# A change to a kernel

A Trainium2 kernel in raw Bass. Each change is traced through the code before it is run; then its result is given, and at the end why.

## The inputs

The reference program's inputs, by name, type and shape:

~~~text
L0_attn_x: float32 [32, 256, 128]
L0_attn_w_qkv: float32 [384, 128]
L0_attn_b_qkv: float32 [384]
L0_attn_w1_write: float32 [64, 128]
L0_attn_w2_write: float32 [64, 128]
L0_attn_w1_read: float32 [64, 128]
L0_attn_w2_read: float32 [64, 128]
L0_attn_w_out: float32 [128, 128]
L0_attn_b_out: float32 [128]
L0_attn_decay_logits: float32 [16]
L0_attn_bias_scale: float32 [16]
L0_ffn_Wg: float32 [128, 8]
L0_ffn_W1: float32 [8, 128, 256]
L0_ffn_W2: float32 [8, 128, 256]
L0_ffn_W3: float32 [8, 256, 128]
L0_c: float32 [32, 128]
L0_wmod: float32 [128, 768]
~~~

## The kernel

This version passes the check below. Parts that the changes do not touch are left out, as marked.

~~~python
import concourse.bass as bass
from concourse import mybir
from contextlib import ExitStack
fp32 = mybir.dt.float32
f32r = mybir.dt.float32r
bf16 = mybir.dt.bfloat16
i32 = mybir.dt.int32
u32 = mybir.dt.uint32
ALU = mybir.AluOpType
ACT = mybir.ActivationFunctionType
AX = mybir.AxisListType
P = 128
NB, T, D = 32, 256, 128
H, DH, PD = 16, 8, 4
NT = T // P
E, HF = 8, 256
NS, NM, NR = 6, 14, 6
COMP_K = ((0, 3, 0), (3, 2, 1), (5, 1, 2))
COMP_Q = ((0, 3, 0), (3, 2, 0), (5, 1, 0))
CAP = NB * T + P
ROW = D + 2
TILES = 136
RING = 8
XROWS = E * CAP + 8 * P
YROWS = 2 * NB * T + 16 * P
NV = NM + NR
RAW0 = NS * NM
TOP = NS * NV
SCALE = float(DH) ** -0.5
EPS = 1e-5
MASK = -1e30
class Signal:
    def __init__(self, sem, per):
        self.sem, self.per = sem, per
def wait(eng, signal, batch, k=None):
    value = batch * signal.per + (signal.per if k is None else k)
    if not isinstance(value, int) or value > 0:
        eng.wait_ge(signal.sem, value)
# ... lines 39 to 52 stand in the diff
    return slice(start, start + count) if isinstance(start, int) else bass.ds(start, count)
def one(batch):
    return span(batch, 1)
def live(batch):
    return not isinstance(batch, int) or 0 <= batch < NB
def before(n, b):
    bank, m = JOBS[n][3], n
    while True:
        m -= 1
        if m < 0:
            m, b = len(JOBS) - 1, b - 1
        if JOBS[m][3] == bank and live(b + JOBS[m][2]):
            return JOBS[m][1], b + JOBS[m][2]
        if isinstance(b, int) and b < -5:
            return None
def iterations(engine, body):
    for b in range(-4, 4):
        body(b, b % 2)
    with engine.Fori(2, NB // 2 - 2) as i:
        body(i * 2, 0)
        body(i * 2 + 1, 1)
# ... lines 74 to 80 stand in the diff
        def sb(stack, name, shape, dt=fp32):
            return stack.enter_context(nc.sbuf_tensor(name, shape, dt))
        held = []
        def sem(name):
            held.append(nc.alloc_semaphore(name=name))
            return held[-1]
        def release(mark):
            with nc.Block() as block:
                @block.gpsimd
                def _(pool):
                    nc.clear_and_free_semaphores(held[mark:])
            del held[mark:]
        def signal(name, per=1):
            return Signal(sem(name), per)
        x_all = sb(whole, "x_all", [P, NB * NT * D])
        run = sb(whole, "run", [P, E], bf16)
        onesb = sb(whole, "onesb", [P, P], bf16)
        ecol = sb(whole, "ecol", [P, E])
        tile_no = sb(whole, "tile_no", [1, TILES])
        pads = sb(whole, "pads", [P, 16, ROW])
        xg = nc.dram_tensor("xg", (XROWS, ROW), fp32).ap()
        yab = nc.dram_tensor("yab", (YROWS, D), fp32).ap()
        kq_rows = [nc.dram_tensor(f"kq_rows{n}", (2, TOP, H, T), bf16).ap() for n in range(2)]
        mod_rows = nc.dram_tensor("mod_rows", (NB, 3 * D), fp32).ap()
        mod = sb(whole, "mod", [P, 6, NB])
        ident = sb(whole, "ident", [P, P])
        mod_stored, zeros_stored = sem("mod_stored"), sem("zeros_stored")
        attention = whole.enter_context(ExitStack())
        a = lambda name, shape, dt=fp32: sb(attention, name, shape, dt)
        w_proj = a("w_proj", [P, 640])
        w_outT = a("w_outT", [P, P])
# ... lines 112 to 132 left out
def setup(nc, stack, sem, sb, v):
    x, mod, ident = v["x"], v["mod"], v["ident"]
    w_proj, decay = v["w_proj"], v["decay"]
    with stack:
# ... lines 137 to 165 left out
        with nc.Block() as block:
# ... lines 167 to 177 left out
            def _(pool):
# ... lines 179 to 217 left out
                for n in range(2):
                    for kq, half in ((0, 1), (1, 0)):
                        main = v["kq_rows"][n][kq, 0:RAW0].rearrange("(s r) h t -> r h s t", s=NS)[DH:NM]
# ... lines 221 to 331 left out
def attend(nc, whole, stack, sb, sem, signal, v):
# ... lines 333 to 337 left out
    with stack.enter_context(ExitStack()):
# ... lines 339 to 360 left out
        st1 = a("st1", [P, NT, 6]); mv1 = a("mv1", [P, NT, 2]); ve1 = a("ve1", [P, NT]); rs1 = a("rs1", [P, NT])
        st2 = a("st2", [P, NT, 6]); mv2 = a("mv2", [P, NT, 2]); ve2 = a("ve2", [P, NT]); rs2 = a("rs2", [P, NT])
        xhat = a("xhat", [P, NT, D])
# ... lines 364 to 375 left out
        attnT = a("attnT", [P, T])
# ... lines 377 to 391 left out
        ready = {j: signal("ready_" + j) for _, j, _, _ in JOBS}
        used = {j: signal("used_" + j) for _, j, _, _ in JOBS}
        sp_settled, dve_settled, pool_settled, init = sem("sp_settled"), sem("dve_settled"), sem("pool_settled"), sem("init")
        stats, var, rstd, normed = signal("stats", 2), signal("var"), signal("rstd"), signal("normed")
        stats2, var2, rstd2, normed2 = signal("stats2", 2), signal("var2"), signal("rstd2"), signal("normed2")
        norm_step, norm_step2 = signal("norm_step", 2), signal("norm_step2", 3)
# ... lines 398 to 403 left out
        rows_loaded = [signal(f"rows_loaded{n}", 48) for n in range(2)]
        pre_ready, maxed = signal("pre_ready", 8), signal("maxed", 8)
# ... lines 406 to 428 left out
        with nc.Block() as block:
            @block.sync
            def _(sp):
                def hold(signal, batch, k=None):
                    wait(sp, signal, batch, k)
                    settle(sp, sp_settled)
                def mod_rows(jb, par):
                    hold(staged, jb - 2)
                    sp.dma_start(mod_row[par][:].rearrange("p m d -> p (m d)"),
                                 v["mod_rows"][one(jb), 0:2 * D].broadcast_to([P, 2 * D])).then_inc(mod_loaded[par].sem, 16)
                def slots(par, kq, rows):
                    if rows == "raw":
                        return kq_rows[par][kq, RAW0:TOP].rearrange("(s r) h t -> (r h) s t", s=NS)
                    main = kq_rows[par][kq, 0:RAW0].rearrange("(s r) h t -> r h s t", s=NS)
                    main = main[0:DH] if rows == "dims" else main[DH:NM]
                    return main.rearrange("r h s t -> (r h) s t")
                def spread(dst, parts, kq, done):
                    for s0, count, part in COMP_K if kq == 0 else COMP_Q:
                        src = parts[:, part:part + 1].broadcast_to([parts.shape[0], count, parts.shape[2]]) if kq == 0 else parts[:, 0:count]
                        sp.dma_start(dst[:, s0:s0 + count], src).then_inc(done, 16)
                def store_dims(jb, par):
                    hold(dim_low, jb)
                    for kq in range(2):
                        spread(slots(par, kq, "dims"), dim_part[:, :, kq], kq, dims_stored.sem)
                def store_lines(jb, par):
                    hold(line_low, jb)
                    for kq in range(2):
                        half = slice(kq * P, kq * P + P)
                        spread(slots(par, kq, "raw"), line_part[:, :, kq * T:(kq + 1) * T], kq, lines_stored.sem)
                        spread(slots(par, kq, "decayed")[:, :, half], line_part[:, :, 2 * T + kq * P:2 * T + (kq + 1) * P], kq, lines_stored.sem)
                def load_rows(jb, par, half):
                    heads = slice(8 * half, 8 * half + 8)
                    hold(dims_stored, jb)
                    hold(lines_stored, jb)
                    hold(sc_ready, jb - 2, 4 * half + 4)
                    hold(inc_ready, jb - 2, 4 * half + 4)
                    hold(pre_ready, jb - 2, 4 * half + 4)
                    done = rows_loaded[half].sem
                    sp.dma_start(KT[par][0:TOP, heads, :], kq_rows[par][0, :, heads, :]).then_inc(done, 16)
                    sp.dma_start(QF[par][0:RAW0, heads, :], kq_rows[par][1, 0:RAW0, heads, :]).then_inc(done, 16)
                    sp.dma_start(QI[par][RAW0:TOP, heads, :], kq_rows[par][1, RAW0:TOP, heads, :]).then_inc(done, 16)
                def load_peaks(jb, par, half):
                    hold(used[f"max{half}"], jb)
                    sp.dma_start(QF[par][TOP:TOP + 3, 8 * half:8 * half + 8, :], peakT[half][:]).then_inc(peak_loaded[half].sem, 16)
                def body(b, par):
                    if live(b + 1):
                        load_rows(b + 1, 1 - par, 1)
                    if live(b):
                        load_peaks(b, par, 1)
                    if live(b + 2):
                        store_lines(b + 2, par)
                        load_rows(b + 2, par, 0)
                    if live(b + 1):
                        load_peaks(b + 1, 1 - par, 0)
                    if live(b - 1):
                        mod_rows(b - 1, 1 - par)
                    if live(b + 3):
                        store_dims(b + 3, 1 - par)
                sp.wait_ge(v["mod_stored"], 16)
                sp.wait_ge(v["zeros_stored"], 16 * 4)
                sp.wait_ge(init, 2)
                iterations(sp, body)
            @block.tensor
            def _(pe):
                def incidences(b, par, p):
                    if p % 4 == 0:
                        wait(pe, rows_loaded[p // 4], b)
                    wait(pe, weighed, b, p)
                    for n in range(2):
                        h = 2 * p + n
                        for t in range(NT):
                            blk = slice(t * P, (t + 1) * P)
                            last = nc.tensor.matmul(inc[:, n, t, :], KT[par][:, h, blk], QI[par][:, h, blk],
                                                    start=True, stop=True)
                    last.then_inc(inc_ready.sem, 1)
                def scores(b, par, p):
                    wait(pe, exped, b, p)
                    if p % 4 == 0:
                        wait(pe, peak_loaded[p // 4], b)
                    for n in range(2):
                        h = 2 * p + n
                        nc.tensor.matmul(sc[:, n, 0:T], KT[par][:, h, 0:P], QF[par][:, h, :], start=True, stop=False)
                        nc.tensor.matmul(sc[:, n, T:3 * P], KT[par][:, h, P:T], QF[par][:, h, P:T], start=False, stop=False)
                        last = nc.tensor.matmul(diagonal(sc, n), causal[:], identb[:].unsqueeze(1).broadcast_to([P, 2, P]),
                                                start=False, stop=True)
                    last.then_inc(sc_ready.sem, 1)
                def prescores(b, par, p):
                    if p % 4 == 0:
                        wait(pe, rows_loaded[p // 4], b)
                    wait(pe, maxed, b, p)
                    for n in range(2):
                        h = 2 * p + n
                        nc.tensor.matmul(pre[:, n, 0:P], QF[par][0:TOP, h, 0:P], KT[par][0:TOP, h, 0:P], start=True, stop=False)
                        nc.tensor.matmul(pre[:, n, P:3 * P], QF[par][0:TOP, h, P:T], KT[par][0:TOP, h, :], start=False, stop=False)
                        last = nc.tensor.matmul(diagonal(pre, n), identb[:], causal[:].unsqueeze(1).broadcast_to([P, 2, P]),
                                                start=False, stop=True)
                    last.then_inc(pre_ready.sem, 1)
                def values_out(b, par, p):
                    if p == 0:
                        wait(pe, used["v"], b)
                    if p % 4 == 0:
# ... lines 530 to 539 left out
                def job(n, b, par):
# ... lines 541 to 547 left out
                    if name == "norm":
                        wait(pe, normed, jb)
                        for t in range(NT):
                            last = nc.tensor.transpose(B[:, t * P:(t + 1) * P], xhat[:, t, :], ident[:])
                    elif name == "kq":
                        wait(pe, used["norm"], jb)
# ... lines 554 to 556 left out
                    elif name[:-1] == "line" and name != "lineT":
                        t = int(name[-1])
                        wait(pe, used["norm"], jb)
                        nc.tensor.matmul(B[:, 64:256], hT[par][:, 1 + t * P:1 + (t + 1) * P], w_proj[:, 448:640], start=True, stop=True)
                        last = nc.tensor.matmul(B[:, 0:64], hT[par][:, t * P:(t + 1) * P], w_proj[:, 384:448], start=True, stop=True)
                    elif name == "lineT":
# ... lines 563 to 566 left out
                    elif name == "v":
                        wait(pe, used["norm"], jb)
# ... lines 569 to 583 left out
                    elif name == "attnT":
                        wait(pe, used["head1"], jb)
                        for t in range(NT):
                            last = nc.tensor.transpose(B[:, t * P:(t + 1) * P], attn[:, t, :], ident[:])
                    elif name == "out":
                        wait(pe, used["attnT"], jb)
                        last = nc.tensor.matmul(B[:, 0:T], w_outT[:], attnT[:], start=True, stop=True)
                    elif name == "res":
                        wait(pe, used["out"], jb)
                        for t in range(NT):
                            last = nc.tensor.transpose(B[:, t * P:(t + 1) * P], yT[:, t * P:(t + 1) * P], ident[:])
                    elif name == "norm2":
                        wait(pe, staged, jb)
                        for t in range(NT):
                            last = nc.tensor.transpose(B[:, t * P:(t + 1) * P], stage[par][:, t, 0, 0:D], ident[:])
                    elif name == "rank":
                        wait(pe, hot_added, jb)
                        wait(pe, run_added, jb - 1)
                        nc.tensor.matmul(B[:, 0:NT * E], trib[:], hot_sum[:].rearrange("p t e -> p (t e)"),
                                         start=True, stop=False)
                        nc.tensor.matmul(B[:, E:2 * E], onesb[:], hot_sum[:, 0, :], start=False, stop=False)
                        last = nc.tensor.matmul(B[:, 0:NT * E].rearrange("p (t e) -> p t e", t=NT), onesb[:],
                                                run[:].unsqueeze(1).broadcast_to([P, NT, E]), start=False, stop=True)
                    elif name == "route":
                        wait(pe, used["norm2"], jb)
                        for t in range(NT):
                            last = nc.tensor.matmul(B[:, t * E:(t + 1) * E], h2T[:, t * P:(t + 1) * P], v["wg_sb"][:],
                                                    start=True, stop=True)
                    last.then_inc(ready[name].sem, 1)
                def body(b, par):
                    for p in range(8):
                        if p == 0 and live(b) and not live(b - 1):
                            incidences(b, par, 0)
                        if live(b):
                            scores(b, par, p)
                        if p < 7 and live(b):
                            incidences(b, par, p + 1)
                        if p == 7 and live(b) and live(b + 1):
                            incidences(b + 1, 1 - par, 0)
                        small = [n for n, (slot, name, off, bk) in enumerate(JOBS) if slot == p]
                        for n in small[:1]:
# ... lines 625 to 631 stand in the diff
                            values_out(b, par, p - 1)
                        if p == 0 and live(b - 1):
                            values_out(b - 1, 1 - par, 7)
                        for n in small[2:]:
                            job(n, b, par)
                pe.wait_ge(init, 2)
                iterations(pe, body)
            @block.vector
            def _(dve):
                def body(b, par):
                    for p in range(8):
                        if p == 0 and live(b) and not live(b - 1):
                            weigh(b, 0)
                        if live(b):
                            wait(dve, sc_ready, b, p + 1)
                            wait(dve, weighed, b, p + 1)
                            diag = sc[:, :, 0:512].rearrange("p n (t k) -> p n t k", t=2)[:, :, :, 0:P]
                            nc.vector.tensor_tensor(diag, diag, tt[p % 2][:], ALU.add).then_inc(added.sem, 1)
                        if p < 7 and live(b):
                            weigh(b, p + 1)
                        if p == 7 and live(b) and live(b + 1):
                            weigh(b + 1, 0)
                        pb, pp = prescore(b, p)
                        if live(pb):
                            half, i = pp // 4, 2 * (pp % 4)
                            wait(dve, pre_ready, pb, pp + 1)
                            nc.vector.reduce_max(peak[half][:, i:i + 2, :],
                                                 pre[:, :, 0:3 * P].rearrange("p n (g k) -> p n g k", g=3), AX.X)\
                              .then_inc(maxed.sem, 1)
                            if pp % 4 == 3:
                                split_peaks(pb, half)
                        extras(b, par, p)
                def weigh(b, p):
                    wait(dve, inc_ready, b, p + 1)
                    wait(dve, added, b, p - 1)
                    nc.vector.tensor_tensor(
                        tt[p % 2][:], inc[:], decay[:, 2 * p:2 * p + 2, :].unsqueeze(2).broadcast_to([P, 2, NT, P]),
                        ALU.mult).then_inc(weighed.sem, 1)
                def split_peaks(jb, half):
                    wait(dve, maxed, jb, 4 * half + 4)
                    q = peak_q[:].rearrange("p t h -> p h t")
                    nc.vector.tensor_tensor(q, peak[half][:, :, 0:2], peak[half][:, :, 0:3:2], ALU.max).then_inc(peak_step.sem, 1)
                    wait(dve, peak_step, jb, 4 * half + 1)
                    wait(dve, ready[f"max{half}"], jb - 1)
                    part = peak_part[half]
                    nc.vector.tensor_scalar(part[:, :, 0, :], peak_q[:], -1.0, None, ALU.mult).then_inc(peak_step.sem, 1)
                    wait(dve, peak_step, jb, 4 * half + 2)
                    nc.vector.scalar_tensor_tensor(out=peak_rest[:, 0], in0=peak_q[:], scalar=-1.0, in1=part[:, :, 0, :],
                                                   op0=ALU.mult, op1=ALU.subtract).then_inc(peak_step.sem, 1)
                    wait(dve, peak_step, jb, 4 * half + 3)
                    nc.vector.tensor_copy(part[:, :, 1, :], peak_rest[:, 0]).then_inc(peak_step.sem, 1)
                    wait(dve, peak_step, jb, 4 * half + 4)
                    nc.vector.tensor_tensor(part[:, :, 2, :], peak_rest[:, 0], part[:, :, 1, :], ALU.subtract).then_inc(peak_split.sem, 1)
                def first_stats(jb):
                    wait(dve, normed, jb - 1)
                    settle(dve, dve_settled)
                    for t in range(NT):
                        nc.vector.bn_stats(st1[:, t, :], x_all[:, span(jb * T + t * D, D)]).then_inc(stats.sem, 1)
                    wait(dve, stats, jb, 2)
                    wait(dve, rstd, jb - 1)
                    settle(dve, dve_settled)
                    for t in range(NT):
# ... lines 694 to 700 stand in the diff
                        wait(dve, used["route"], jb)
                        settle(dve, dve_settled)
                        for t in range(NT):
                            last = nc.vector.max(top[:, t, :], lg[:, t, :])
                        last.then_inc(route_step.sem, 1)
                        wait(dve, route_step, jb, 1)
                        settle(dve, dve_settled)
                        for t in range(NT):
                            last = nc.vector.max_index(topi[:, t, :], top[:, t, :], lg[:, t, :])
                        last.then_inc(route_step.sem, 1)
                        wait(dve, gap_exp, jb - 1)
                        nc.vector.tensor_tensor(gap[:], top[:, :, 1], top[:, :, 0], ALU.subtract).then_inc(gapped.sem, 1)
                        wait(dve, route_step, jb, 2)
                        nc.vector.tensor_copy(topf[:], topi[:]).then_inc(route_step.sem, 1)
                    if p == 1 and live(b - 1):
                        heads_norm(b - 1, 1)
                    if p == 1 and live(b - 3):
                        jb = b - 3
                        wait(dve, route_step, jb, 3)
                        nc.vector.tensor_tensor(
                            hot[:], v["iota8"][:].unsqueeze(1).unsqueeze(1).broadcast_to([P, NT, 2, E]),
                            topf[:, :, 0:2].unsqueeze(3).broadcast_to([P, NT, 2, E]), ALU.is_equal)\
                          .then_inc(route_step.sem, 1)
                        wait(dve, route_step, jb, 4)
                        wait(dve, run_added, jb - 1)
                        wait(dve, ready["rank"], jb - 1)
                        nc.vector.tensor_tensor(hot_sum[:], hot[:, :, 0, :], hot[:, :, 1, :], ALU.add)\
                          .then_inc(hot_added.sem, 1)
                    if p == 3 and live(b - 3):
                        jb, mine = b - 3, stage[1 - par]
                        wait(dve, ready["rank"], jb)
                        B = bank[BANK["rank"]]
                        nc.vector.tensor_tensor(slot_at[:], B[:, 0:NT * E].rearrange("p (t e) -> p t e", t=NT),
                                                v["ebase"][:].unsqueeze(1).broadcast_to([P, NT, E]), ALU.add)\
                          .then_inc(used["rank"].sem, 1)
                        wait(dve, hot_added, jb)
                        nc.vector.tensor_tensor(run[:], run[:], hot_sum[:, 0, :], ALU.add).then_inc(route_step.sem, 1)
                        wait(dve, used["rank"], jb)
                        nc.vector.tensor_tensor(slot_pick[:], hot[:],
                                                slot_at[:].unsqueeze(2).broadcast_to([P, NT, 2, E]), ALU.mult)\
                          .then_inc(route_step.sem, 1)
                        wait(dve, route_step, jb, 5)
                        nc.vector.tensor_tensor(run[:], run[:], hot_sum[:, 1, :], ALU.add).then_inc(run_added.sem, 1)
                        wait(dve, route_step, jb, 6)
                        nc.vector.reduce_sum(slot_f[:].rearrange("p t k -> p (t k)"),
                                             slot_pick[:].rearrange("p t k e -> p (t k) e"), AX.X)\
                          .then_inc(route_step.sem, 1)
                        wait(dve, gap_exp, jb)
                        nc.vector.tensor_scalar(eg1[:], egap[:], 1.0, None, ALU.add).then_inc(route_step.sem, 1)
                        wait(dve, route_step, jb, 7)
                        wait(dve, scattered, jb - 1)
                        nc.vector.tensor_copy(slot_i[:], slot_f[:]).then_inc(slots_ready.sem, 1)
                        wait(dve, route_step, jb, 8)
                        nc.vector.reciprocal(mine[:, :, 0, D + 1], eg1[:]).then_inc(route_step.sem, 1)
                        wait(dve, route_step, jb, 9)
                        nc.vector.tensor_tensor(mine[:, :, 1, D + 1], mine[:, :, 0, D + 1], egap[:], ALU.mult)\
                          .then_inc(probs.sem, 1)
                    if p == 6 and live(b):
                        heads_norm(b, 0)
                    if p == 6 and live(b - 1):
                        jb = b - 1
                        wait(dve, ready["res"], jb)
                        xs = x_all[:, span(jb * T, T)]
                        nc.vector.tensor_tensor(xs, bank[BANK["res"]][:, 0:T], xs, ALU.add).then_inc(used["res"].sem, 1)
                        wait(dve, used["res"], jb)
                        wait(dve, normed2, jb - 1)
                        settle(dve, dve_settled)
                        for t in range(NT):
                            nc.vector.bn_stats(st2[:, t, :], x_all[:, span(jb * T + t * D, D)]).then_inc(stats2.sem, 1)
                        wait(dve, stats2, jb, 2)
                        wait(dve, rstd2, jb - 1)
                        settle(dve, dve_settled)
# ... lines 773 to 779 stand in the diff
                        nc.vector.reduce_sum(norm_sq[:], square[:].rearrange("p k c h -> p k h c"), AX.X).then_inc(sums.sem, 1)
                        wait(dve, sums, jb)
                        wait(dve, logged, jb - 1)
                        nc.vector.tensor_scalar(norm_half[:], norm_sq[:], 1e-24, -0.5, ALU.max, ALU.mult)
                        nc.vector.tensor_scalar(norm_sq[:], norm_sq[:], 1e-24, None, ALU.max).then_inc(clamped.sem, 1)
                    if p == 7 and live(b - 2):
                        jb = b - 2
                        wait(dve, ready["route"], jb)
                        wait(dve, route_step, jb - 1, 2)
                        B = bank[BANK["route"]]
                        nc.vector.tensor_copy(lg[:], B[:, 0:NT * E].rearrange("p (t e) -> p t e", t=NT))\
                          .then_inc(used["route"].sem, 1)
                def heads_norm(jb, half):
                    wait(dve, ready[f"head{half}"], jb)
                    wait(dve, used[f"head{1 - half}"], jb if half else jb - 1)
                    B = bank[BANK[f"head{half}"]][:, :].rearrange("p (t q r) -> p t q r", t=NT, r=32)
                    nc.vector.reciprocal(rden[:], B[:, :, :, DH]).then_inc(recip.sem, 1)
                    wait(dve, recip, jb, half + 1)
                    if half == 0:
                        wait(dve, ready["attnT"], jb - 1)
                    nc.vector.tensor_tensor(
                        attn[:, :, 64 * half:64 * half + 64].rearrange("p t (q d) -> p t q d", d=DH), B[:, :, :, 0:DH],
                        rden[:].unsqueeze(3).broadcast_to([P, NT, 8, DH]), ALU.mult).then_inc(used[f"head{half}"].sem, 1)
                nc.vector.memset(three_halves[:], 1.5)
                for n in range(2):
                    nc.vector.memset(QF[n][:], 0.0)
                    nc.vector.memset(QI[n][:], 0.0)
                    nc.vector.memset(KT[n][96:P], 1.0)
                    nc.vector.memset(VP[n][:], 0.0)
                    last = nc.vector.memset(hT[n][:, 0:1], 0.0)
                last.then_inc(init, 1)
# ... lines 811 to 817 left out
            def _(act):
                def evacuate(name, jb, par):
                    B = bank[BANK[name]]
                    wait(act, ready[name], jb)
                    done = used[name].sem
                    if name == "norm":
                        wait(act, ready["v"], jb - 2)
                        nc.scalar.activation(hT[par][:, 1:T + 1], B[:, 0:T], ACT.Identity, bias=mod[:, 0, one(jb)],
                                             scale=mod[:, 1, one(jb)]).then_inc(done, 1)
                    elif name == "kq":
# ... lines 828 to 832 left out
                        wait(act, used["kq"], jb)
                        wait(act, dims_stored, jb - 1)
                        nc.scalar.activation(dim_part[:, 0], dim_val[:], ACT.Copy).then_inc(dim_high.sem, 1)
                    elif name == "lineT":
# ... lines 837 to 850 left out
                        nc.scalar.activation(peakT[half][:], B[0:24, 0:T], ACT.Copy).then_inc(done, 1)
                    elif name == "attnT":
                        nc.scalar.activation(attnT[:], B[:, 0:T], ACT.Copy).then_inc(done, 1)
                    elif name == "out":
                        wait(act, ready["res"], jb - 1)
                        nc.scalar.activation(yT[:], B[:, 0:T], ACT.Identity, bias=v["gate_bias"][:, one(jb)],
                                             scale=mod[:, 2, one(jb)]).then_inc(done, 1)
                    elif name == "norm2":
                        wait(act, ready["route"], jb - 1)
                        nc.scalar.activation(h2T[:], B[:, 0:T], ACT.Copy).then_inc(done, 1)
                def exponentials(b, p):
                    wait(act, added, b, p + 1)
                    wait(act, pv_ready, b, p - 1)
                    nc.scalar.activation(PT[p % 2][:], sc[:, :, 0:3 * P], ACT.Exp).then_inc(exped.sem, 1)
                def heads_out(jb, half):
                    wait(act, pv_ready, jb, 4 * half + 4)
                    wait(act, ready[f"head{1 - half}"], jb if half else jb - 1)
                    nc.scalar.activation(headT[:], pv[:, :, :].rearrange("p q t -> p (q t)"),
                                         ACT.Copy).then_inc(head_out.sem, 1)
                def body(b, par):
                    for p in range(8):
                        if live(b):
                            exponentials(b, p)
                        small = [(name, off) for slot, name, off, bk in JOBS if slot == p and live(b + off)]
                        for name, off in small:
                            if name[:-1] != "head" and name not in ("res", "route", "rank"):
                                evacuate(name, b + off, (par + off) % 2)
                        if p == 0 and live(b - 1):
                            heads_out(b - 1, 1)
                        if p == 4 and live(b):
                            heads_out(b, 0)
# ... lines 882 to 899 stand in the diff
                            wait(act, newton_step, b + 2)
                            nc.scalar.activation(root[:], norm_ln[:], ACT.Exp, scale=-0.5).then_inc(rooted.sem, 1)
                        if p == 2 and live(b - 3):
                            wait(act, gapped, b - 3)
                            wait(act, probs, b - 4)
                            nc.scalar.activation(egap[:], gap[:], ACT.Exp).then_inc(gap_exp.sem, 1)
                act.wait_ge(init, 2)
                iterations(act, body)
            @block.gpsimd
# ... lines 909 to 941 stand in the diff
                    nc.gpsimd.tensor_scalar(ve[:], mv[:, :, 1], EPS, None, ALU.add).then_inc(stepped.sem, 1)
                    wait(pool, stepped, jb, 1)
                    wait(pool, last_read, jb - 1)
                    nc.gpsimd.tensor_tensor(rs[:], ve[:], v["neg_half"][:], ALU.pow).then_inc(done.sem, 1)
                def normalise(jb, rstd, mv, rs, xhat, stepped, done, read):
                    each = [P, NT, D]
                    wait(pool, read, jb - 1)
                    nc.gpsimd.tensor_tensor(xhat[:], x_all[:, span(jb * T, T)].rearrange("p (t d) -> p t d", t=NT),
                                            mv[:, :, 0:1].broadcast_to(each), ALU.subtract).then_inc(stepped.sem, 1)
                    wait(pool, rstd, jb)
                    wait(pool, stepped, jb, 2)
                    nc.gpsimd.tensor_tensor(xhat[:], xhat[:], rs[:].unsqueeze(2).broadcast_to(each), ALU.mult)\
                      .then_inc(done.sem, 1)
                def modulate(jb, par):
                    each = [P, NT, D]
                    wait(pool, normed2, jb)
                    wait(pool, mod_loaded[par], jb, 16 - 8 * par)
                    nc.gpsimd.tensor_tensor(xhat2[:], xhat2[:], mod_row[par][:, 1:2, :].broadcast_to(each), ALU.mult)\
                      .then_inc(norm_step2.sem, 1)
                    wait(pool, scattered, jb - 2)
                    wait(pool, ready["norm2"], jb - 2)
                    nc.gpsimd.tensor_copy(stage[par][:, :, :, D].bitcast(i32), v["ids"][:, one(jb)].rearrange("p b t k -> p (b t) k"))
                    wait(pool, norm_step2, jb, 3)
                    nc.gpsimd.tensor_tensor(stage[par][:, :, :, 0:D], xhat2[:].unsqueeze(2).broadcast_to([P, NT, 2, D]),
                                            mod_row[par][:, 0:1, :].unsqueeze(1).broadcast_to([P, NT, 2, D]), ALU.add)\
                      .then_inc(staged.sem, 1)
                def scatter(jb, par):
                    wait(pool, staged, jb)
                    wait(pool, slots_ready, jb)
                    wait(pool, probs, jb)
                    settle(pool, pool_settled)
# ... lines 973 to 977 left out
                def crosses(jb):
                    wait(pool, used["line1"], jb)
                    wait(pool, crossed, jb - 1)
                    settle(pool, pool_settled)
                    for n in range(2):
                        k2 = slice(NT * n, NT * n + NT)
                        p1 = lines[:, n].rearrange("p t (i h) -> p t i h", h=H)
                        p2 = lines[:, 2 + n].rearrange("p t (j h) -> p t j h", h=H)
                        for t in range(NT):
                            last = nc.gpsimd.tensor_tensor(
                                outer[:, NT * n + t].rearrange("p (i j) h -> p i j h", i=PD),
                                p1[:, t].unsqueeze(2).broadcast_to([P, PD, PD, H]), p2[:, t].unsqueeze(1).broadcast_to([P, PD, PD, H]),
                                ALU.mult)
                    last.then_inc(outered.sem, 1)
                    wait(pool, outered, jb)
                    wait(pool, squares, jb - 1)
                    wait(pool, line_turn, jb - 1)
                    by_kind = outer[:].rearrange("p (k t) f h -> p k t f h", k=2)
                    nc.gpsimd.tensor_tensor(cross_first, by_kind[:, :, :, 1:4, :], by_kind[:, :, :, 4:13:4, :], ALU.subtract)
                    for r, (f0, f1) in enumerate(((11, 14), (13, 7), (6, 9))):
                        last = nc.gpsimd.tensor_tensor(cross_last[:, :, :, r, :], by_kind[:, :, :, f0, :], by_kind[:, :, :, f1, :], ALU.subtract)
                    last.then_inc(crossed.sem, 1)
                def line_values(jb):
                    wait(pool, rooted, jb)
                    a0, a1 = newton
                    nc.gpsimd.tensor_tensor(a0[:], root[:], root[:], ALU.mult).then_inc(newton_step.sem, 1)
                    wait(pool, newton_step, jb, 1)
                    nc.gpsimd.tensor_tensor(a1[:], a0[:], norm_half[:], ALU.mult).then_inc(newton_step.sem, 1)
                    wait(pool, newton_step, jb, 2)
                    nc.gpsimd.tensor_tensor(a0[:], a1[:], three_halves[:].unsqueeze(2).broadcast_to([P, KT2, H]), ALU.add)\
                      .then_inc(newton_step.sem, 1)
                    wait(pool, newton_step, jb, 3)
                    nc.gpsimd.tensor_tensor(a1[:], a0[:], root[:], ALU.mult).then_inc(newton_step.sem, 1)
                    wait(pool, newton_step, jb, 4)
                    nc.gpsimd.tensor_tensor(a0[:], a1[:], v["line_scale"][:], ALU.mult).then_inc(newton_step.sem, 1)
                    wait(pool, newton_step, jb, 5)
                    wait(pool, ready["lineT"], jb - 1)
                    nc.gpsimd.tensor_tensor(line_tok[:].rearrange("p (k t) r h -> p k t r h", k=2),
                                            cross_all.rearrange("p k t (r h) -> p k t r h", h=H),
                                            a0[:].rearrange("p (k t) h -> p k t h", k=2).unsqueeze(3).broadcast_to([P, 2, NT, 6, H]), ALU.mult)\
                      .then_inc(line_turn.sem, 1)
                def decayed(jb):
                    wait(pool, used["lineT"], jb)
                    nc.gpsimd.tensor_tensor(
                        line_val[:, 2 * T:3 * T].rearrange("p (n k) -> p n k", n=2),
                        line_val[:, 0:2 * T].rearrange("p (n k) -> p n k", n=4)[:, 0:4:3, :],
                        v["line_decay"][:], ALU.mult).then_inc(line_decayed.sem, 1)
# ... lines 1025 to 1311 left out
~~~

## The check

Each version is built for the chip and then run in the instruction-level simulator with its race detector on. The run must end, and the outputs must be finite and agree with the reference within bounds. A version can fail by a data race, a semaphore race, a deadlock, NaN or inf, wrong values, a read of memory that it has not written, or a refusal by the build. The simulator fills memory that was never written with NaN and refuses most reads of bytes that still belong to an earlier tile. The race detector takes semaphore waits and drains, with what follows from them, as order. Queue order serves between TensorE's matmuls and transposes, except in the row-tile case below; on another engine it does not order a compute instruction's write after an earlier compute instruction's read, whatever the distance. It also counts as data races, when nothing orders them, two engines on one PSUM bank and 32-partition quadrant, reads included; two matmuls from different row tiles of one tiling mode into one bank and quadrant; and two Pool instructions in which different Q7 cores both read or both write the same 16 partitions, the cores being counted from each operand's start partition. A wait on an engine's compute instruction covers its earlier compute instructions. Most reads of SBUF or PSUM bytes last written under another tensor's name are refused, padding included.

## Change 1, to the kernel above

~~~diff
--- before.py
+++ after.py
@@ -39,14 +39,14 @@
 def settle(eng, settled):
     eng.sem_inc(settled, 1)
 JOBS = [
-    (0, "v", 1, 0),
-    (1, "max1", 0, 0), (1, "head1", -1, 1),
-    (2, "norm", 3, 0), (2, "rank", -3, 1), (2, "lineT", 2, 0),
-    (3, "line0", 3, 0), (3, "attnT", -1, 1), (3, "norm2", -2, 0),
-    (4, "line1", 3, 0), (4, "out", -1, 1),
-    (5, "max0", 1, 1), (5, "kq", 3, 0), (5, "head0", 0, 1),
-    (6, "res", -1, 0),
-    (7, "route", -2, 0),
+    (0, "v", 1, 1), (0, "norm", 3, 0),
+    (1, "line0", 3, 0), (1, "head1", -1, 1),
+    (2, "max1", 0, 0), (2, "rank", -3, 1), (2, "line1", 3, 0),
+    (3, "kq", 3, 0), (3, "attnT", -1, 1), (3, "norm2", -2, 0),
+    (4, "out", -1, 1),
+    (5, "head0", 0, 1),
+    (6, "max0", 1, 1), (6, "res", -1, 0),
+    (7, "lineT", 3, 1), (7, "route", -2, 0),
 ]
 BANK = {name: bank for _, name, _, bank in JOBS}
 def span(start, count):
@@ -74,7 +74,7 @@
     for b in range(NB - 4, NB + 4):
         body(b, b % 2)
 def prescore(b, p):
-    return (b, p + 7) if p < 1 else (b + 1, p - 1)
+    return (b, p + 6) if p < 2 else (b + 1, p - 2)
 def build(nc, x, w_qkv, b_qkv, w1_write, w2_write, w1_read, w2_read, w_out, b_out,
           decay_logits, bias_scale, Wg, W1, W2, W3, c, wmod, out):
     with ExitStack() as whole:
@@ -625,7 +625,7 @@
                             job(n, b, par)
                         pb, pp = prescore(b, p)
                         if live(pb):
-                            prescores(pb, par if p < 1 else 1 - par, pp)
+                            prescores(pb, par if p < 2 else 1 - par, pp)
                         for n in small[1:2]:
                             job(n, b, par)
                         if p > 0 and live(b):
@@ -694,7 +694,7 @@
                         last = nc.vector.bn_aggr(mv1[:, t, :], st1[:, t, :])
                     last.then_inc(var.sem, 1)
                 def extras(b, par, p):
-                    if p == 3 and live(b + 4):
+                    if p == 5 and live(b + 4):
                         first_stats(b + 4)
                     if p == 0 and live(b - 3):
                         jb = b - 3
@@ -773,7 +773,7 @@
                         for t in range(NT):
                             last = nc.vector.bn_aggr(mv2[:, t, :], st2[:, t, :])
                         last.then_inc(var2.sem, 1)
-                    if p == 7 and live(b + 3):
+                    if p == 4 and live(b + 3):
                         jb = b + 3
                         wait(dve, squares, jb)
                         wait(dve, newton_step, jb - 1)
@@ -882,18 +882,18 @@
                         if p == 6 and live(b + 3):
                             wait(act, dim_rested, b + 3)
                             nc.scalar.activation(dim_part[:, 1], dim_rest[:], ACT.Copy).then_inc(dim_mid.sem, 1)
-                        if p == 2 and live(b + 2):
+                        if p == 0 and live(b + 2):
                             wait(act, line_decayed, b + 2)
                             wait(act, lines_stored, b + 1)
                             nc.scalar.activation(line_part[:, 0, :], line_val[:], ACT.Copy).then_inc(line_high.sem, 1)
-                        if p == 3 and live(b + 2):
+                        if p == 2 and live(b + 2):
                             wait(act, line_rested, b + 2)
                             nc.scalar.activation(line_part[:, 1, :], line_rest[:], ACT.Copy).then_inc(line_mid.sem, 1)
-                        if p == 6 and live(b + 3):
+                        if p == 4 and live(b + 3):
                             wait(act, crossed, b + 3)
                             wait(act, sums, b + 2)
                             nc.scalar.activation(square[:].rearrange("p (k t) r h -> p k t (r h)", k=2), cross_all, ACT.Square).then_inc(squares.sem, 1)
-                        if p == 7 and live(b + 3):
+                        if p == 5 and live(b + 3):
                             wait(act, clamped, b + 3)
                             nc.scalar.activation(norm_ln[:], norm_sq[:], ACT.Ln).then_inc(logged.sem, 1)
                             wait(act, logged, b + 3)
@@ -909,33 +909,33 @@
             def _(pool):
                 def body(b, par):
                     for p in range(8):
-                        if p == 5 and live(b + 4):
-                            inverse_std(b + 4, var, mv1, ve1, norm_step, rs1, rstd, normed)
-                            normalise(b + 4, rstd, mv1, rs1, xhat, norm_step, normed, ready["norm"])
                         if p == 0 and live(b + 2):
-                            line_values(b + 2)
+                            decayed(b + 2)
                         if p == 0 and live(b - 2):
                             inverse_std(b - 2, var2, mv2, ve2, norm_step2, rs2, rstd2, normed2)
                             normalise(b - 2, rstd2, mv2, rs2, xhat2, norm_step2, normed2, staged)
                             modulate(b - 2, par)
-                        if p == 2 and live(b + 2):
-                            decayed(b + 2)
-                        if p == 2 and live(b + 2):
+                        if p == 1 and live(b + 2):
                             wait(pool, line_high, b + 2)
                             nc.gpsimd.tensor_tensor(line_rest[:], line_val[:], line_part[:, 0, :], ALU.subtract).then_inc(line_rested.sem, 1)
-                        if p == 3 and live(b + 2):
+                        if p == 2 and live(b + 2):
                             wait(pool, line_mid, b + 2)
                             nc.gpsimd.tensor_tensor(line_part[:, 2, :], line_rest[:], line_part[:, 1, :], ALU.subtract).then_inc(line_low.sem, 1)
+                        if p == 3 and live(b + 3):
+                            crosses(b + 3)
                         if p == 4 and live(b - 3):
                             scatter(b - 3, 1 - par)
                         if p == 5 and live(b + 3):
-                            crosses(b + 3)
-                        if p == 6 and live(b + 3):
                             wait(pool, dim_high, b + 3)
                             nc.gpsimd.tensor_tensor(dim_rest[:], dim_val[:], dim_part[:, 0], ALU.subtract).then_inc(dim_rested.sem, 1)
+                        if p == 6 and live(b + 3):
+                            line_values(b + 3)
                         if p == 7 and live(b + 3):
                             wait(pool, dim_mid, b + 3)
                             nc.gpsimd.tensor_tensor(dim_part[:, 2], dim_rest[:], dim_part[:, 1], ALU.subtract).then_inc(dim_low.sem, 1)
+                        if p == 7 and live(b + 4):
+                            inverse_std(b + 4, var, mv1, ve1, norm_step, rs1, rstd, normed)
+                            normalise(b + 4, rstd, mv1, rs1, xhat, norm_step, normed, ready["norm"])
                 def inverse_std(jb, var, mv, ve, stepped, rs, done, last_read):
                     wait(pool, var, jb)
                     settle(pool, pool_settled)
~~~

### Trace

1. Hunks in order.
 - `JOBS`: `v` moves to bank 1, `norm` to slot 0, `line0`/`line1`/`kq` to slots 1/2/3, `max1` to slot 2, `max0` to slot 6 (bank 1), `lineT` to slot 7, offset 3, bank 1. This changes `BANK`, `before` and every `ready`/`used` order.
 - `prescore`: lag 1 becomes 2, which moves `pre`, `pre_ready`, `maxed` and `peak`.
 - PE: parity choice `p < 2` for `prescores`.
 - DVE: `first_stats` at p 5, `sums`/`clamped` at p 4.
 - ACT: `line_high` at p 0, `line_mid` at p 2, `square` at p 4, `Ln`/`Exp` at p 5.
 - Pool: `decayed` p 0, `line_rest` p 1, `line_low` p 2, `crosses` p 3, `dim_rest` p 5, `line_values(b + 3)` p 6, first norm p 7.

2. Norm chain. Is normalised data there for slot 0? `first_stats(b + 4)` runs on DVE at p 5 and `normalise(b + 4)` on Pool at p 7. The next trip's `norm` is for (b+1)+3 = b+4 and waits `normed`. `hT[par]` is overwritten after `ready["v"]` of jb-2. In trip b, `v` is batch b+1 and `norm` is b+3, and `v` is issued first in slot 0, so that wait can be met.

3. Line chain, trip b, batch b+3: `line1` in slot 2, evacuated by ACT at p 2; `crosses` on Pool at p 3 waits `used["line1"]`; `square` on ACT at p 4 waits `crossed`; DVE `sums` and `clamped` at p 4; ACT `Ln` at p 5; Pool `line_values` at p 6; `lineT` in slot 7. In trip b+1 that batch is (b+1)+2: `decayed` p 0, `line_high` p 0, `line_rest` p 1, `line_mid` p 2, `line_low` p 2, then `store_lines`. Every wait points back to an earlier slot or an earlier place in the same slot. The wait `newton_step` of jb-1 in `sums` looks at Pool p 6 of the trip before, which precedes it.

4. Dim chain: `kq` slot 3, `dim_rest` p 5, `dim_mid` p 6, `dim_low` p 7, `store_dims` last in SP. `dims_stored` of jb-1, waited on by ACT at p 3, comes from the previous SP trip. The body of the `kq` evacuation is partly left out; nothing printed closes a loop there.

5. Prescores. Lag 2 gives (b, 6) and (b, 7) at p 0 and 1, and (b+1, 0..5) at p 2..7. `split_peaks(b, 1)` follows pp 7 at p 1 and `max1` is in slot 2. `split_peaks(b+1, 0)` follows pp 3 at p 5 and `max0` is in slot 6. Operands and parities agree: `par if p < 2 else 1 - par`. Row loads for pp 0 come from the earlier SP trip's `load_rows(b + 2, par, 0)`, and those for pp 4 from the first line of SP's own trip.

6. Bank 1 order now, within one trip: `v`(b+1), `head1`(b-1), `rank`(b-3), `attnT`(b-1), `out`(b-1), `head0`(b), `max0`(b+1), `lineT`(b+3). `before(n, b)` returns the previous live job of the bank. Its use in `job` falls in lines 541 to 547, which are left out. The function has no other printed use, and it yields exactly the name and batch whose `used` a bank reuse must wait for. Without such a wait PE would write a bank that DVE still reads, which the Trainium skill's PSUM page names as a collision on bank and quadrant.

7. Could each bank 1 hand-over be released before PE needs it? `head1` needs `used["v"]`: ACT p 0. `rank` needs `used["head1"]`: `heads_norm(b - 1, 1)` in DVE p 1, earlier than slot 2. `attnT` needs `used["rank"]` from DVE `extras` at p 3, the same slot, but `attnT` is `small[1:2]`, after `prescores`, so DVE can pass its `reduce_max` first. `out` needs ACT p 3. `head0` needs ACT p 4.

8. `max0` needs `used["head0"]` of batch b. That is incremented only in `heads_norm(b, 0)`, called by `if p == 6 and live(b)` in `extras`. Slot 6 is [`max0`, `res`], so `max0` is `small[:1]`. PE at p 6 issues `scores(b, 6)`, `incidences(b, 7)`, `job(max0)`, and only then `prescores(b+1, 4)`.
 DVE at p 6 goes: `wait(dve, sc_ready, b, 7)` and the add, `weigh(b, 7)`, then `wait(dve, pre_ready, pb, pp + 1)` with pb = b+1, pp = 4, and only afterwards `extras(b, par, 6)`.
 So PE holds `prescores(b+1, 4)` behind `used["head0"]`, and DVE holds `used["head0"]` behind `pre_ready` from that same call.

9. Numbers. Trip b = -1: `max0` is batch 0 and `head0` of -1 is not live, so `before` goes back past it (`out` and `attnT` of -2 are not live either) to `v` of batch 0, released by ACT at p 0; no stall. Trip b = 0: `max0` is batch 1 and `before` gives (`head0`, 0), so PE waits for `used["head0"]` ≥ 1. DVE waits for `pre_ready` ≥ 1·8+5 = 13 while PE has issued prescores up to (1, 3), count 12. Neither value can move: `heads_norm` has one `half == 0` call, and only PE raises `pre_ready`. DVE's queue is strict FIFO, and PE matmuls keep program order by the Trainium skill's TensorE page, so neither steps over its wait. A middle trip such as b = 10 has the same pair. At b = 31, batch 32 is not live and neither `max0` nor the prescore is issued.

10. Did the old table have this? `max0` sat in slot 5 ahead of `head0`, and the next bank 1 job after `head0` was `head1` in slot 1 of the next trip, after DVE's p 6. The cycle comes from moving `max0` behind `head0`.

11. Remaining hand-overs, bank 0: `norm` after `route` (DVE p 7 of the trip before), `line0` after `norm` (ACT p 0), `max1` after `line0` (ACT p 1), `line1` after `max1`, `kq` after `line1`, `norm2` after `kq`, `res` after `norm2`, `route` after `res` (DVE p 6). `lineT` after `max0` is ACT p 6. None waits on a later place.

12. Weighing: the line and norm chains are consistently retimed. The PE and DVE cycle at p 6 of trip 0 is met on every schedule, given the bank reuse wait in the unseen lines of `job`. Were that wait absent, the fault would be a race on bank 1 instead. The forecast is a deadlock.

Verdict before the run: it deadlocks (chance of passing: 5 in 100).

### Result

The version failed with a semaphore race.

~~~text
SemaphoreRace: SP (I-378) increments semaphore 169:rows_loaded1 from 48 to 64 and is not ordered after PE (I-1009)'s wait for it >= 48, which can be met by SP (I-333) (incremented it to 16), SP (I-334) (incremented it to 32), SP (I-335) (incremented it to 48) and also by SP (I-334) (incremented it to 32), SP (I-335) (incremented it to 48) and this update: on hardware the wait may pass after either.
~~~

## Trying a fix

I-378 lifts rows_loaded1 from 48 to 64, so it belongs to load_rows(1, .., 1) in trip 0; PE's I-1009 wants batch 0's 48. For batch 1 the holds on batch -1 vanish. Formerly store_dims(2) supplied the order: its kq stood in slot 5 behind prescores(0, 4), which waits for rows_loaded1. Change 1 puts kq in slot 3 and max0 in slot 6 ahead of that prescore, so neither store_dims(2) nor load_peaks(0, .., 0) covers the wait. Later trips have sc_ready. The repair can order SP's load after batch 0's three increments. Placing max0 second in slot 6 does this through used["max0"], and it also breaks the cycle of step 8, where PE holds prescores(b+1, 4) behind used["head0"]. An extra hold would leave that cycle.

~~~diff
--- before.py
+++ after.py
@@ -46,5 +46,5 @@
     (4, "out", -1, 1),
     (5, "head0", 0, 1),
-    (6, "max0", 1, 1), (6, "res", -1, 0),
+    (6, "res", -1, 0), (6, "max0", 1, 1),
     (7, "lineT", 3, 1), (7, "route", -2, 0),
 ]
~~~

In trip -1 PE now issues prescores(0, 4) before max0 of batch 0; load_peaks waits for that max0 before trip 0 loads batch 1. In trip 0 DVE gets pre_ready 13 and reaches heads_norm before max0 needs it. The orders within both banks stay as they were, and res needs only earlier slots. The remaining risk is another fault of the large retiming, especially in the waits of left-out evacuations. A pass is more likely than not. Chance of passing: 77 in 100.

The patched version passed the check.

The run confirms the swap in slot 6 under the check; the patched version was not run on a chip. It cures the reported race by placing `max0` behind `prescores(b+1, 4)`, and keeps change 1's slots. That the same swap breaks a cycle is not proven: no run reached it, and the bank reuse wait is a guess at left-out lines 541 to 547. The check reported nothing else.

## Why change 1 failed

For a wait for at least a count, an uncounted increment is safe if ordered after the wait or after the counted increments. The race detector applies that rule. Before the change, the `kq` evacuation and the `dim` chain, partly in left-out lines, gave that order. A chip could be harmed: the Trainium skill's DMA page says two DMAs in flight on one semaphore can satisfy a wait before the first has landed.

The trace in hindsight. Step 5 stopped short, though what it states is true. It placed the loads for pp 4 at "the first line of SP's own trip" and checked only that data would be there. It did not ask what keeps the next batch's `load_rows` from raising the same semaphore before PE's wait. Step 4 had even walked `kq` to `store_dims` without noticing that `kq` now precedes `prescores(0, 4)`. Step 1 never listed `rows_loaded`.

Step 12 therefore ranked a later event first: the reported load opens SP's trip 0, while the cycle of steps 8 and 9 sits at p 6 of that trip. Its alternative, a race on bank 1 if the reuse wait were absent, is not the reported fault either: that is on `rows_loaded1`. That cycle is not shown false; no run tested it. The patched version does not have it, since `max0` now follows `prescores(b+1, 4)`.

To carry over. When jobs are re-slotted, check for each semaphore reused across batches that every increment of the next batch is still ordered after the consumer's wait or after the increments it counts, with the holds evaluated for the first batches, where `jb - 2` makes them vanish.
